# Softmax row-max shift: max rows carried with positive sign, constant key rows made negative, and the combine and hi/lo split rewritten with tensor_reduce

A Trainium2 kernel in raw Bass, reviewed for correctness before it was run.

## The reference

~~~python
import numpy as np
import jax
import jax.numpy as jnp
def _softmax(x, axis=-1):
    return jax.nn.softmax(x, axis=axis)
def _gelu(x):
    return jax.nn.gelu(x, approximate=True)
def _silu(x):
    return jax.nn.silu(x)
def _sigmoid(x):
    return jax.nn.sigmoid(x)
def _layernorm(x, axis=-1, eps=1e-05):
    m = jnp.mean(x, axis=axis, keepdims=True)
    v = jnp.var(x, axis=axis, keepdims=True)
    return (x - m) / jnp.sqrt(v + eps)
def _scatter_add(tgt, idx, src, axis=0):
    return tgt.at[idx].add(src)
def _segment_sum(src, seg, n):
    return jax.ops.segment_sum(src, seg, n)
kernel_name = 'mk_seq_postln_d1_jaxref_r8_d1e1ea'
def setup_inputs(seed: int=0):
    np.random.seed(seed)
    _w = jnp.asarray
    def _L0_attn_setup():
        import jax, jax.numpy as jnp
        import numpy as np
        B, T, C = (2, 256, 256)
        NH = 16
        G = 4
        NKV = NH // G
        HD = C // NH
        BASE = 10000.0
        def _rope(x):
            b, h, t, d = x.shape
            half = d // 2
            theta = 1.0 / BASE ** (jnp.arange(0, half, dtype=jnp.float32) * 2.0 / d)
            ang = jnp.arange(h, dtype=jnp.float32)[:, None] * theta[None, :]
            cos = jnp.cos(ang)[None, :, None, :]
            sin = jnp.sin(ang)[None, :, None, :]
            xs = x.reshape(b, h, t, half, 2)
            x0, x1 = (xs[..., 0], xs[..., 1])
            out = jnp.stack([x0 * cos - x1 * sin, x1 * cos + x0 * sin], axis=-1)
            return out.reshape(b, h, t, d)
        key = jax.random.key(seed)
        ks = jax.random.split(key, 9)
        s = 0.02
        return {'x': jax.random.normal(ks[0], (B, T, C), jnp.float32), 'wq_w': jax.random.normal(ks[1], (C, C), jnp.float32) * s, 'wq_b': jax.random.normal(ks[2], (C,), jnp.float32) * s, 'wk_w': jax.random.normal(ks[3], (C // G, C), jnp.float32) * s, 'wk_b': jax.random.normal(ks[4], (C // G,), jnp.float32) * s, 'wv_w': jax.random.normal(ks[5], (C // G, C), jnp.float32) * s, 'wv_b': jax.random.normal(ks[6], (C // G,), jnp.float32) * s, 'cp_w': jax.random.normal(ks[7], (C, C), jnp.float32) * s, 'cp_b': jax.random.normal(ks[8], (C,), jnp.float32) * s}
    _L0_attn_in = _L0_attn_setup()
    def _L0_ffn_setup():
        import jax, jax.numpy as jnp
        import numpy as np
        TOP_K = 4
        key = jax.random.key(seed)
        ks = jax.random.split(key, 9)
        B, T, D, H, NE = (2, 128, 256, 176, 16)
        s = 0.02
        return {'x': jax.random.normal(ks[0], (B, T, D), jnp.float32), 'gate_w': jax.random.normal(ks[1], (NE, D), jnp.float32) * s, 'gate_b': jax.random.normal(ks[2], (NE,), jnp.float32) * s, 'w1_shared': jax.random.normal(ks[3], (D, H), jnp.float32) * s, 'w2_shared': jax.random.normal(ks[4], (H, D), jnp.float32) * s, 'w3_shared': jax.random.normal(ks[5], (D, H), jnp.float32) * s, 'w1_routed': jax.random.normal(ks[6], (NE, D, H), jnp.float32) * s, 'w2_routed': jax.random.normal(ks[7], (NE, H, D), jnp.float32) * s, 'w3_routed': jax.random.normal(ks[8], (NE, D, H), jnp.float32) * s}
    _L0_ffn_in = _L0_ffn_setup()
    _d = {'L0_attn_x': _L0_attn_in['x'], 'L0_attn_wq_w': _L0_attn_in['wq_w'], 'L0_attn_wq_b': _L0_attn_in['wq_b'], 'L0_attn_wk_w': _L0_attn_in['wk_w'], 'L0_attn_wk_b': _L0_attn_in['wk_b'], 'L0_attn_wv_w': _L0_attn_in['wv_w'], 'L0_attn_wv_b': _L0_attn_in['wv_b'], 'L0_attn_cp_w': _L0_attn_in['cp_w'], 'L0_attn_cp_b': _L0_attn_in['cp_b'], 'L0_ffn_gate_w': _L0_ffn_in['gate_w'], 'L0_ffn_gate_b': _L0_ffn_in['gate_b'], 'L0_ffn_w1_shared': _L0_ffn_in['w1_shared'], 'L0_ffn_w2_shared': _L0_ffn_in['w2_shared'], 'L0_ffn_w3_shared': _L0_ffn_in['w3_shared'], 'L0_ffn_w1_routed': _L0_ffn_in['w1_routed'], 'L0_ffn_w2_routed': _L0_ffn_in['w2_routed'], 'L0_ffn_w3_routed': _L0_ffn_in['w3_routed']}
    _x0 = _d['L0_attn_x']
    _d['L0_attn_x'] = jax.random.normal(jax.random.fold_in(jax.random.key(seed), 1), (2, 1024, 256), dtype=_x0.dtype)
    del _x0
    return _d
def reference(L0_attn_x, L0_attn_wq_w, L0_attn_wq_b, L0_attn_wk_w, L0_attn_wk_b, L0_attn_wv_w, L0_attn_wv_b, L0_attn_cp_w, L0_attn_cp_b, L0_ffn_gate_w, L0_ffn_gate_b, L0_ffn_w1_shared, L0_ffn_w2_shared, L0_ffn_w3_shared, L0_ffn_w1_routed, L0_ffn_w2_routed, L0_ffn_w3_routed):
    def _L0_attn_ref(x, wq_w, wq_b, wk_w, wk_b, wv_w, wv_b, cp_w, cp_b):
        import jax, jax.numpy as jnp
        import numpy as np
        B, T, C = (2, 256, 256)
        NH = 16
        G = 4
        NKV = NH // G
        HD = C // NH
        BASE = 10000.0
        def _rope(x):
            b, h, t, d = x.shape
            half = d // 2
            theta = 1.0 / BASE ** (jnp.arange(0, half, dtype=jnp.float32) * 2.0 / d)
            ang = jnp.arange(h, dtype=jnp.float32)[:, None] * theta[None, :]
            cos = jnp.cos(ang)[None, :, None, :]
            sin = jnp.sin(ang)[None, :, None, :]
            xs = x.reshape(b, h, t, half, 2)
            x0, x1 = (xs[..., 0], xs[..., 1])
            out = jnp.stack([x0 * cos - x1 * sin, x1 * cos + x0 * sin], axis=-1)
            return out.reshape(b, h, t, d)
        b, t, c = x.shape
        q = x @ wq_w.T + wq_b
        k = x @ wk_w.T + wk_b
        v = x @ wv_w.T + wv_b
        q = q.reshape(b, t, NH, HD).transpose(0, 2, 1, 3)
        k = k.reshape(b, t, NKV, HD).transpose(0, 2, 1, 3)
        v = v.reshape(b, t, NKV, HD).transpose(0, 2, 1, 3)
        q = _rope(q)
        k = _rope(k)
        k = jnp.repeat(k, G, axis=1)
        v = jnp.repeat(v, G, axis=1)
        att = jnp.einsum('bhqd,bhkd->bhqk', q, k) / HD ** 0.5
        mask = jnp.tril(jnp.ones((t, t), dtype=bool))
        att = jnp.where(mask[None, None], att, -jnp.inf)
        att = jax.nn.softmax(att, axis=-1)
        y = jnp.einsum('bhqk,bhkd->bhqd', att, v)
        y = y.transpose(0, 2, 1, 3).reshape(b, t, c)
        return y @ cp_w.T + cp_b
    def _L0_ffn_ref(x, gate_w, gate_b, w1_shared, w2_shared, w3_shared, w1_routed, w2_routed, w3_routed):
        import jax, jax.numpy as jnp
        import numpy as np
        TOP_K = 4
        n_experts = w1_routed.shape[0]
        logits = jnp.einsum('ed,btd->bte', gate_w, x)
        scores = jax.nn.sigmoid(logits) + gate_b
        weights, indices = jax.lax.top_k(scores, TOP_K)
        weights = weights / weights.sum(-1, keepdims=True)
        shared_out = jax.nn.silu(x @ w1_shared) * (x @ w3_shared) @ w2_shared
        one_hot = jax.nn.one_hot(indices, n_experts, dtype=x.dtype)
        router_probs = (weights[..., None] * one_hot).sum(-2)
        h1 = jnp.einsum('btd,edc->btec', x, w1_routed)
        h2 = jnp.einsum('btd,edc->btec', x, w3_routed)
        h3 = jax.nn.silu(h1 * h2)
        experts_out = jnp.einsum('btec,ecd->bted', h3, w2_routed)
        routed_out = jnp.einsum('bted,bte->btd', experts_out, router_probs)
        return shared_out + routed_out
    x = L0_attn_x
    x = _layernorm(x + _L0_attn_ref(x, L0_attn_wq_w, L0_attn_wq_b, L0_attn_wk_w, L0_attn_wk_b, L0_attn_wv_w, L0_attn_wv_b, L0_attn_cp_w, L0_attn_cp_b), axis=-1)
    x = _layernorm(x + _L0_ffn_ref(x, L0_ffn_gate_w, L0_ffn_gate_b, L0_ffn_w1_shared, L0_ffn_w2_shared, L0_ffn_w3_shared, L0_ffn_w1_routed, L0_ffn_w2_routed, L0_ffn_w3_routed), axis=-1)
    return x
_drawn_inputs = setup_inputs
def setup_inputs(seed=0):
    import zlib
    import numpy as np
    out = dict(_drawn_inputs(seed))
    spreads = {}
    factors = {'L0_attn_wq_w': 8.0,
     'L0_attn_wq_b': 8.0,
     'L0_attn_wk_w': 8.0,
     'L0_attn_wk_b': 8.0,
     'L0_attn_wv_w': 6.62,
     'L0_attn_wv_b': 7.534,
     'L0_attn_cp_w': 5.026,
     'L0_attn_cp_b': 2.935,
     'L0_ffn_gate_w': 8.0,
     'L0_ffn_gate_b': 8.0,
     'L0_ffn_w1_shared': 4.098,
     'L0_ffn_w2_shared': 4.049,
     'L0_ffn_w3_shared': 4.041,
     'L0_ffn_w1_routed': 8.0,
     'L0_ffn_w2_routed': 8.0,
     'L0_ffn_w3_routed': 8.0}
    for name, (base, spread) in spreads.items():
        noise = np.random.default_rng([zlib.crc32(name.encode()), seed]).standard_normal(out[name].shape)
        drawn = base * np.exp(spread * noise) if base else spread * noise
        out[name] = jnp.asarray(drawn.astype(out[name].dtype))
    for name, factor in factors.items():
        out[name] = (out[name] * factor).astype(out[name].dtype)
    return out
~~~

## The kernel before

This version passed the check below.

Parts that the change does not touch are left out, as marked.

~~~python
from contextlib import ExitStack
import concourse.bass as bass
import numpy as np
from concourse import mybir
F32 = mybir.dt.float32
F32R = mybir.dt.float32r
BF16 = mybir.dt.bfloat16
U16 = mybir.dt.uint16
U32 = mybir.dt.uint32
ALU = mybir.AluOpType
ACT = mybir.ActivationFunctionType
AX_X = mybir.AxisListType.X
P = 128
B, T, C = 2, 1024, 256
NH, G = 16, 4
NKV = NH // G
HD = C // NH
KVW = NKV * HD
KC = C // P
TT = T // P
HALF = 512
NHALF = T // HALF
TH = HALF // P
NE, HID, TOPK = 16, 176, 4
HALL = (NE + 1) * HID
NCH = -(-HALL // P)
NCR = NE * HID // P
LAST = HALL - (NCH - 1) * P
EPS = 1e-5
NEG = -1e30
I32 = mybir.dt.int32
GROUPS = B * T // HALF
PROBROWS = 3 * NE
PAIRS = ((0, 0), (0, 1), (0, 2), (1, 0), (1, 1), (2, 0))
ROWS = len(PAIRS) * HD
MROWS = 2
QROWS = ROWS + MROWS
NSLOT = 3
NPROB = 3
assert NHALF * NKV == TT
NREST = 4
WLOADQ, WLOADK, WLOADS1, WLOADS2 = 2, 5, 3, 4
WARM = 9
NT = B * TT
NX = NE + 1
KA, KB, KB2 = P, HID - P, 64
REG = B * T + P
META = 3 * TOPK
ROW = C + META
NTILE = 2 * -(-(B * T * TOPK // P + NE) // 2)
NRP = NTILE // 2
NSHP = NT // 2
EARLY = 4
NFULL = ((GROUPS - 1) * HALF * TOPK - NE * (P - 1)) // P // 4 * 4
NPAIR = NRP + NSHP
LASTR = EARLY + NRP - 1
MOST = (B * T * TOPK - P) // P + NE
assert MOST == NTILE - 1
ADDER = (("pool", "pool"), ("pe", "pe"), ("pool", "dve"), ("pe", "pool"), ("dve", "pe"), ("pool", "pe"), ("dve", "pe"), ("dve", "pe"))
SUMS = [(n, t) for n in range(NSHP) for t in range(2) if ADDER[n][t] == "pe"]
FIRST_LATE = [s for s in SUMS if s[0] >= 2][0]
POOLED = [(n, t) for n in range(NSHP) for t in range(2) if ADDER[n][t] == "pool"]
POWS_AFTER = {(2, 0): (0, 1), (3, 1): (2, 3), (5, 0): (4,)}
FAR = B * T * TOPK
NXS, NYS, NSEL = 3, 2, 6
NSCAT = 8
PAD0 = 5
HEADGROUPS = [(b, q, g) for b in range(B) for q in range(NHALF) for g in range(NKV)]
NK = len(HEADGROUPS)
# ... lines 70 to 92 left out
S_KINDS = ("proj", "v", "smax", "norm", "cp", "gate", "rank", "list")
T_KINDS = ("wT", "xT", "st", "mrow", "yT", "x1T")
STEPS = [(k, n) for k, (_, q, _) in enumerate(HEADGROUPS) for n in range(len(exp_steps(q)))]
STEP_NO = {s: n for n, s in enumerate(STEPS)}
def last_exp(k):
    return ("st", k, len(exp_steps(HEADGROUPS[k][1])) - 1, G - 1)
ORDER = """
# ... lines 100 to 122 left out
def plan():
    streams = {
        "a": first_items(0), "d": [], "l": [], "e": [("evac", k) for k in range(NK)], "m": [("mrow", k) for k in range(NK)],
        "v": [("pv", k, n) for k, n in STEPS], "n": [("norm", k) for k in range(NK)], "r": [],
        "p": later_items(0) + first_items(1) + later_items(1), "x": [("st", k, n, h) for k, n in STEPS for h in range(G)],
# ... lines 128 to 144 left out
LASTU = [("wU", s) for s in range(10, NX)]
# ... lines 146 to 152 left out
              [("counts", 1)], [("tiles", 1)], [("list", 1)]]
    return steps
SEQ = plan()
STEPS_LATE = rows_steps()
LATE = [item for step in STEPS_LATE for item in step]
SLOTS = dict(zip([(i, second) for i in range(-2, 2) for second in range(2)] + [(2, 0), (3, 0), (3, 1), (4, 0), (5, 0), (6, 0)],
                 STEPS_LATE))
def late(i, second):
    return SLOTS.get((i, second), [])
def count(*kinds):
    return {item: n + 1 for n, item in enumerate(i for i in SEQ + LATE if i[0] in kinds)}
S_NO, T_NO = count(*S_KINDS), count(*T_KINDS)
LAST_NORM = [i for i in SEQ if i[0] == "norm"][-1]
BEFORE_LATE = {"S": sum(i[0] in S_KINDS for i in SEQ), "T": sum(i[0] in T_KINDS for i in SEQ)}
PV_NO, EVAC_NO = count("pv"), count("evac")
PROJ_NO, CP_NO, LN_NO = count("proj"), count("cp"), count("ln")
SEL_NO = {item: n + 1 for n, item in enumerate(
    i for i in SEQ if i[0] == "st" and i[3] == G - 1 and exp_steps(HEADGROUPS[i[1]][1])[i[2]][2])}
LASTCP = ("cp", B - 1, TT - 1)
UNDER = 5
LAST_AT = {-2: LASTU[0:1], -1: LASTU[1:3], 0: LASTU[3:UNDER], 1: LASTU[UNDER:]}
LOWS_AFTER = {1: LASTU[0:1], 2: LASTU[1:2], 3: LASTU[2:]}
BASE, TOP = 16512, 229344
CONSTS, MASKS = 15, 10
ONES_PAIR = 1.0019378662109375
QAT = (1, 2, 0)
BOUNDED = "counted on the chip from 16 experts and 80 tiles"
WORDER = [i[1:] for i in SEQ if i[0] == "wsplit"]
AORDER = [u for u in WORDER if u[0] != "wB"]
BORDER = [u for u in WORDER if u[0] == "wB"]
def attention_moe(nc, x, wq_w, wq_b, wk_w, wk_b, wv_w, wv_b, cp_w, cp_b, gate_w, gate_b,
                  w1_shared, w2_shared, w3_shared, w1_routed, w2_routed, w3_routed,
                  rot_q, rot_k, expert_of, iota_e, out):
    xs_dram = nc.dram_tensor("xs_scratch", (NX * REG, ROW), F32, kind="Internal").ap()
    y4_dram = nc.dram_tensor("y4_scratch", (FAR, C), F32, kind="Internal").ap()
    ctx = ExitStack()
    with ctx:
        def sem(name):
            return ctx.enter_context(nc.semaphore(name))
        def pb(name, shape, dt=F32, stack=ctx):
            return stack.enter_context(nc.psum_tensor(name, shape, dt))
        place = [BASE]
        def sb(name, shape, dt=F32):
            width = 2 if dt is BF16 else 4
            size = -(-int(np.prod(shape[1:])) * width // 32) * 32
            t = nc.alloc_sbuf_tensor_at(name, shape, dt, offset=place[0])
            place[0] += size
            assert place[0] <= TOP, name
            return t
# ... lines 202 to 216 left out
        base = sb("base", [P, NE])
        jcol = sb("jcol", [P, 1])
        j128 = sb("j128", [P, 1])
        lg = sb("lg", [P, TH, NE])
        top = sb("top", [P, TH, 8])
        idx = sb("idx", [P, TH, 8], U32)
        hit = sb("hit", [P, TH, TOPK, NE])
        pick = sb("pick", [P, TH, NE], BF16)
        tsum = sb("tsum", [P, TH, 1])
        trec = sb("trec", [P, TH, 1])
        slotf = sb("slotf", [P, TH, NE])
        slots = sb("slots", [P, TH, TOPK])
        slotu = sb("slotu", [P, GROUPS, TH, TOPK], U32)
        nt = sb("nt", [P, 4, NE])
        er = sb("er", [P, 4])
        nu = sb("nu", [P, NE + 1])
        du = sb("du", [P, NE])
        rep = sb("rep", [P, 2, P])
        E_b = sb("E_b", [P, NTILE])
        EI = sb("EI", [1, NTILE], I32)
        RI = sb("RI", [1, NTILE], I32)
        BI = sb("BI", [1, NE], I32)
        MX = sb("MX", [P, 2, G, TH])
        M2 = sb("M2", [P, MROWS, G * TH], BF16)
        MT = sb("MT", [MROWS * G * TH, P], BF16)
        st1 = sb("st1", [P, 6])
        mv1 = sb("mv1", [P, 3, 2])
        ve1 = sb("ve1", [P, 3, 1])
        rs1 = sb("rs1", [P, 3, 1])
        sh1 = sb("sh1", [P, 3, 1])
        prs = sb("prs", [P, 2, 2, TOPK])
        sel = sb("sel", [P, NSEL, 2, 2])
        dst = sb("dst", [P, NSEL, 2], U32)
        st2 = sb("st2", [P, 2, 6])
        mv2 = sb("mv2", [P, NSHP, 2, 2])
        ve2 = sb("ve2", [P, NSHP, 2])
        rs2 = sb("rs2", [P, NSHP, 2])
        sh2 = sb("sh2", [P, NSHP, 2])
        work = place[0]
        xh = sb("xh", [P, 2, 2, KC, P], F32R)
        xl = sb("xl", [P, 2, 2, KC, P], F32R)
        h1 = sb("h1", [P, 2, HID])
        z = sb("z", [P, 2, HID])
        t_ = sb("t", [P, 2, HID])
        w_ = sb("w", [P, 2, 2 * P])
        gh = sb("gh", [P, 2, 2, 2, P], F32R)
        gl = sb("gl", [P, 2, 2, 2, P], F32R)
        x1L = sb("x1L", [P, 2, KC, P])
        work_end = place[0]
        place[0] = work
        prob = sb("prob", [P, NPROB, G, HALF])
        place[0] = max(place[0], work_end)
        at_wA = place[0]
        wA = sb("wA", [P, NX, 2, C], F32R)
# ... lines 271 to 303 left out
        KS = [sb("KS0", [QROWS, NKV, T], BF16)]
        V = [sb("V0", [P, TT, NKV, 2 * HD])]
# ... lines 306 to 309 left out
        QS = sb("QS", [QROWS, NSLOT, 2 * G, HALF], BF16)
        KS.append(sb("KS1", [QROWS, NKV, T], BF16))
        V.append(sb("V1", [P, TT, NKV, 2 * HD]))
        y = [sb("y0", [P, TH, C])]
        O = sb("O", [P, 2, HALF])
# ... lines 315 to 412 left out
        ID, WT, DT = slice(C, C + TOPK), slice(C + TOPK, C + 2 * TOPK), slice(C + 2 * TOPK, ROW)
# ... lines 414 to 431 left out
        def _(sp):
# ... lines 433 to 443 left out
            def keys_part(b, half, part):
                c = slice(half * HALF, (half + 1) * HALF)
                sp.wait_ge((s_part1, s_part2, s_part3)[part], PROJ_NO[("proj", b, 0, half)])
                if (part, half) == (0, 0):
                    sp.wait_ge(s_ones[b], 2)
                for a, pair in enumerate(PAIRS):
                    if pair[1] == part:
                        sp.dma_start(KS[b][a * HD:(a + 1) * HD, :, c], kp[:, part, c]).then_inc(s_kload[b][half], 16)
            def queries_part(s, part):
                b, q, g = HEADGROUPS[2 * s]
# ... lines 454 to 479 left out
            def freed(u):
                if u == ("wB", 0, 3):
                    sp.wait_ge(s_wzero, 1)
                    sp.wait_ge(s_part3, len(PROJ_NO))
                    sp.wait_ge(s_Sfree, max(S_NO[("v", B - 1)], S_NO[("proj", B - 1, KC, 1)]))
                    sp.wait_ge(s_Tfree, T_NO[("wT", 3)])
                elif u == ("wU", 1):
# ... lines 487 to 496 left out
            def run(item):
# ... lines 498 to 504 left out
                elif kind == "qload":
# ... lines 506 to 515 left out
                    if s == 3:
                        sp.wait_ge(s_const, CONSTS)
                        sp.dma_start(xs_dram[NE * REG:NE * REG + NE * P, :].rearrange("(m p) c -> p m c", p=P),
                                     padrow[:, :].unsqueeze(1).to_broadcast([P, NE, ROW])).then_inc(s_pad, 16)
                elif kind == "mrow":
                    k = item[1]
                    sp.wait_ge(s_Tfree, T_NO[item])
# ... lines 523 to 578 left out
            sp.wait_ge(s_out, 16 * NSHP)
        @block.gpsimd
        def _(pool):
            chain = [0]
# ... lines 583 to 586 left out
            for m in (ident, ident_b, mask_b, padrow):
                nc.gpsimd.memset(m[:, :], 0.0).then_inc(s_const, 1)
            for m in (tri_b, ones_b):
                nc.gpsimd.memset(m[:, :], 1.0).then_inc(s_const, 1)
            pool.wait_ge(s_const, 6)
            for m in (ident, ident_b):
                nc.gpsimd.affine_select(out=m[:, :], in_=m[:, :], compare_op=ALU.not_equal, fill=1.0, base=0,
                                        pattern=[[-1, P]], channel_multiplier=1).then_inc(s_const, 1)
            nc.gpsimd.affine_select(out=mask_b[:, :], in_=mask_b[:, :], compare_op=ALU.is_ge, fill=NEG, base=0,
                                    pattern=[[-1, P]], channel_multiplier=1).then_inc(s_const, 1)
            nc.gpsimd.affine_select(out=tri_b[:, :], in_=tri_b[:, :], compare_op=ALU.is_ge, fill=0.0, base=-1,
                                    pattern=[[1, P]], channel_multiplier=-1).then_inc(s_const, 1)
            nc.gpsimd.memset(eps_pow[:, :], -0.5).then_inc(s_const, 1)
            nc.gpsimd.memset(padrow[:, ID], -1.0).then_inc(s_const, 1)
            pool.dma_start(cp_n[:, :, :], cp_w.rearrange("(m p) c -> p m c", p=P)).then_inc(s_wload2, 16)
            pool.dma_start(cpb_b[:, :], cp_b.partition_broadcast(P)).then_inc(s_wload2, 16)
            pool.dma_start(gb_b[:, :], gate_b.partition_broadcast(P)).then_inc(s_wload2, 16)
            pool.dma_start(iota_b[:, :], iota_e.partition_broadcast(P)).then_inc(s_wload2, 16)
            nc.gpsimd.iota(x1row[:, :, DT], pattern=[[P * TOPK, NT], [1, TOPK]], base=-FAR, channel_multiplier=TOPK,
                           allow_small_or_imprecise_dtypes=True).then_inc(s_const, 1)
            nc.gpsimd.iota(jcol[:, :], pattern=[[0, 1]], base=0, channel_multiplier=1,
                           allow_small_or_imprecise_dtypes=True).then_inc(s_const, 1)
            nc.gpsimd.iota(j128[:, :], pattern=[[0, 1]], base=0, channel_multiplier=P,
                           allow_small_or_imprecise_dtypes=True).then_inc(s_const, 1)
            nc.gpsimd.memset(KS[1][:, :, :].bitcast(F32), ONES_PAIR).then_inc(s_ones[1], 1)
            nc.gpsimd.memset(V[1][:, :, :, HD:2 * HD], 1.0).then_inc(s_ones[1], 1)
            def scatter_rows(b, q, n):
                h = b * NHALF + q
                i, k = divmod(n, TOPK)
                if n == 0:
                    pool.wait_ge(s_slot, h + 1)
                    pool.wait_ge(s_const, CONSTS)
                nc.gpsimd.indirect_dma_start(
                    xs_dram, bass.IndirectOffsetOnAxis(ap=slotu[:, h, i, k:k + 1], axis=0),
                    x1row[:, tile_of(b, q * TH + i), :], None, bounds_check=NX * REG - 1,
                    oob_is_err=False).then_inc(s_scat[h], 16)
            def run(item):
                kind = item[0]
                if kind == "split":
                    _, b, m, half = item
                    n = PROJ_NO[("proj", b, m, half)] - 1
                    rows = KVW if m == 0 else P
                    part = (kp if m == 0 else qp[:, m - 1, :, :])[:, :, half * HALF:(half + 1) * HALF]
                    pool.wait_ge(s_part2, n + 1)
                    nc.gpsimd.tensor_tensor(part[:, 2, :], rest[0:rows, n % NREST, :], part[:, 1, :], ALU.subtract).then_inc(s_part3, 1)
                elif kind == "norm":
                    b, i = divmod(item[1], NHALF * NKV)
                    if item[1] == 0:
                        pool.wait_ge(s_wload2, 16 * WLOADS2)
                    if i == 0:
                        pool.wait_ge(s_T, T_NO[("xT", b, KC - 1, NHALF - 1)])
                    row = x1[:, tile_of(b, i), :]
                    nc.gpsimd.tensor_tensor(row, row, cpb_b[:, :], ALU.add).then_inc(s_res, 1)
                elif item in SEL_NO:
                    _, k, n, _ = item
                    pool.wait_ge(s_Tfree, T_NO[item])
                    blk = prob[:, (PV_NO[("pv", k, n)] - 1) % NPROB, :, 0:P]
                    nc.gpsimd.affine_select(out=blk, in_=blk, compare_op=ALU.is_ge, fill=0.0, base=0,
                                            pattern=[[0, G], [1, P]], channel_multiplier=-1).then_inc(s_diag, 1)
                elif kind == "cp":
                    n = CP_NO[item] - 1
                    pool.wait_ge(s_var, n + 1)
                    nc.gpsimd.tensor_tensor(rs1[:, n % 3, :], ve1[:, n % 3, :], eps_pow[:, 0:1], ALU.pow).then_inc(s_rs1, 1)
                    pool.wait_ge(s_rs1, n + 1)
                    nc.gpsimd.tensor_scalar(sh1[:, n % 3, :], mv1[:, n % 3, 0:1], rs1[:, n % 3, 0:1], -1.0,
                                            ALU.mult, ALU.mult).then_inc(s_rstd, 1)
                elif kind == "wzero":
                    pool.wait_ge(s_part3, len(PROJ_NO))
                    pool.wait_ge(s_Sfree, max(S_NO[("v", B - 1)], S_NO[("proj", B - 1, KC, 1)]))
                    nc.gpsimd.memset(wB_raw[:, :, :], 0.0).then_inc(s_wzero, 1)
                elif kind == "wsplit":
                    u = item[1:]
# ... lines 659 to 661 left out
                    hi, lo, raw = weight_part(u)
                    nc.gpsimd.tensor_tensor(lo, raw, hi.bitcast(F32), ALU.subtract).then_inc(s_wlo, 1)
                elif kind == "scat":
                    scatter_rows(*item[1:])
            for item in SEQ:
                run(item)
            pool.wait_ge(s_pv, len(PV_NO))
            nc.gpsimd.memset(w_[:, :, :], 0.0).then_inc(s_gzero, 1)
            for n in range(TH):
                run(("cp", B - 1, TT - TH + n))
                for u in LOWS_AFTER.get(n, ()):
                    pool.wait_ge(s_whi2, LASTU.index(u) + 1)
                    hi, lo, raw = weight_part(u)
                    nc.gpsimd.tensor_tensor(lo, raw, hi.bitcast(F32), ALU.subtract).then_inc(s_wlo2, 1)
            def send(n):
                pool.wait_ge(s_sel, n + 1)
                for t, s in enumerate((s_y0, s_y1)):
                    if 2 * n + t == MOST:
                        return
                    pool.wait_ge(s, EARLY + n + 1)
                    nc.gpsimd.indirect_dma_start(
                        y4_dram, bass.IndirectOffsetOnAxis(ap=dst[:, n % NSEL, t:t + 1], axis=0),
                        ys[:, n % NYS, t, :], None, bounds_check=FAR - 1, oob_is_err=False).then_inc(s_ysc[n % NYS], 16)
            for n in range(NSCAT):
                scatter_rows(B - 1, NHALF - 1, n)
# ... lines 687 to 690 left out
            def token_rows(n, t):
                i = 2 * n + t
                pool.wait_ge((s_y4a, s_y4b)[t][n], 16)
                link(nc.gpsimd.tensor_tensor(y4[:, i, 0:2, :], y4[:, i, 0:2, :], y4[:, i, 2:4, :], ALU.add))
                link(nc.gpsimd.tensor_tensor(y4[:, i, 0, :], y4[:, i, 0, :], y4[:, i, 1, :], ALU.add))
                if n >= EARLY:
                    pool.wait_ge((s_y0, s_y1)[t], n + NRP + 1)
                nc.gpsimd.tensor_tensor(x1[:, i, :], x1[:, i, :], y4[:, i, 0, :], ALU.add).then_inc(s_added, 1)
            def rstd(n):
                pool.wait_ge(s_var2, n + 1)
                nc.gpsimd.tensor_tensor(rs2[:, n, :], ve2[:, n, :], eps_pow[:, 0:2], ALU.pow).then_inc(s_rstd2, 1)
            for n, t in POOLED:
                token_rows(n, t)
# ... lines 704 to 708 left out
        def _(act):
# ... lines 710 to 715 left out
            def run(item):
# ... lines 717 to 749 left out
                elif kind == "xT":
                    _, b, k, half = item
                    if b and (k, half) == (0, 0):
                        act.wait_ge(s_S, max(S_NO[("v", b - 1)], S_NO[("proj", b - 1, KC, 1)]))
                    act.wait_ge(s_T, T_NO[item])
                    nc.scalar.copy(xT[:, k, half * HALF:(half + 1) * HALF], ps).then_inc(s_Tfree, 1)
# ... lines 756 to 868 left out
                    run(item)
                if 0 <= i < NPAIR:
                    split_gated(i)
                if 0 <= i + 1 < NPAIR:
                    tanh(i + 1)
                for item in late(i, 1):
                    run(item)
                for u in LAST_AT.get(i, ()):
                    act.wait_ge(s_w[u], 32)
                    hi, lo, raw = weight_part(u)
                    nc.scalar.copy(hi, raw).then_inc(s_whi2, 1)
            for n in range(NSHP):
                act.wait_ge(s_shift, n + 1)
                for t in range(2):
                    row = x1[:, 2 * n + t, :]
                    nc.scalar.activation(row, sum_bank(n, t) if (n, t) in SUMS else row, ACT.Identity, scale=rs2[:, n, t:t + 1],
                                         bias=sh2[:, n, t:t + 1]).then_inc(s_norm2, 1)
        @block.vector
        def _(dve):
            chain = [0]
            def link(ins):
                chain[0] += 1
                ins.then_inc(s_dve, 1)
                dve.wait_ge(s_dve, chain[0])
            nc.vector.memset(KS[0][:, :, :].bitcast(F32), ONES_PAIR).then_inc(s_ones[0], 1)
            nc.vector.memset(V[0][:, :, :, HD:2 * HD], 1.0).then_inc(s_ones[0], 1)
            nc.vector.memset(one16[:, :], 1.0)
            nc.vector.memset(nu[:, :], 0.0)
            def route_hits(tiles):
                idf = x1row[:, tiles, ID]
                link(nc.vector.tensor_tensor(
                    hit[:, :, :, :], iota_b[:, :].unsqueeze(1).unsqueeze(1).to_broadcast([P, TH, TOPK, NE]),
                    idf.unsqueeze(3).to_broadcast([P, TH, TOPK, NE]), ALU.is_equal))
                with nc.allow_low_precision("0 or 1 and their sums below 2, exact in bf16"):
                    nc.vector.tensor_reduce(out=pick[:, :, :], in_=hit[:, :, :, :].rearrange("p i k e -> p i e k"),
                                            op=ALU.add, axis=AX_X).then_inc(s_pick, 1)
            def route_shares(tiles):
                link(nc.vector.tensor_reduce(out=tsum[:, :, 0], in_=top[:, :, 0:TOPK], op=ALU.add, axis=AX_X))
                link(nc.vector.reciprocal(trec[:, :, :], tsum[:, :, :]))
                nc.vector.scalar_tensor_tensor(out=x1row[:, tiles, WT], in0=top[:, :, 0:TOPK], scalar=0.5,
                                               in1=trec[:, :, :].to_broadcast([P, TH, TOPK]), op0=ALU.mult, op1=ALU.mult)
            def run(item):
                kind = item[0]
                if kind in S_KINDS:
                    dve.wait_ge(s_S, S_NO[item])
                    ps = psR if item in LATE else psS[:, (S_NO[item] - 1) % 4, :]
                if item == ("v", 0):
                    dve.wait_ge(s_wload1, 16 * WLOADS1)
                    dve.wait_ge(s_ones[0], 2)
                    dve.wait_ge(s_wload2, 16 * WLOADS2)
                    nc.vector.tensor_scalar(m128[:, :], iota_b[:, :], float(P), None, ALU.mult)
                    nc.vector.tensor_scalar(base[:, :], iota_b[:, :], float(REG), None, ALU.mult)
                    nc.vector.tensor_scalar(regb[:, :], iota_b[:, :], float(REG), None, ALU.mult)
                    link(nc.vector.tensor_scalar(gb_b[:, :], gb_b[:, :], 0.5, None, ALU.add))
                elif item == ("v", 1):
                    dve.wait_ge(s_ones[1], 2)
                if kind == "proj":
                    _, b, m, half = item
                    n = PROJ_NO[item] - 1
                    rows = KVW if m == 0 else P
                    part = (kp if m == 0 else qp[:, m - 1, :, :])[:, :, half * HALF:(half + 1) * HALF]
                    bias = bk[:, 0:1] if m == 0 else bq[:, m - 1:m]
                    dve.wait_ge(s_part1, n + 1)
                    if n >= NREST:
                        dve.wait_ge(s_part3, n - NREST + 1)
                    nc.vector.scalar_tensor_tensor(out=rest[0:rows, n % NREST, :], in0=ps[0:rows, 0:HALF], scalar=bias,
                                                   in1=part[:, 0, :], op0=ALU.add, op1=ALU.subtract).then_inc(s_Sfree, 1)
                elif kind == "v":
                    b = item[1]
                    nc.vector.tensor_tensor(V[b][:, :, :, 0:HD], ps[:, 0:HALF].rearrange("p (i v d) -> p i v d", i=TT, v=NKV),
                                            bv_b[:, :].rearrange("p (v d) -> p v d", v=NKV).unsqueeze(1)
                                            .to_broadcast([P, TT, NKV, HD]), ALU.add).then_inc(s_Sfree, 1)
                elif kind == "smax":
                    _, k, n = item
                    q = HEADGROUPS[k][1]
                    i, heads, cols, dist, c0 = max_units(q)[n]
                    if n == 0 and k:
                        dve.wait_ge(s_m2, k)
                    src = ps[:, 0:len(heads) * dist].rearrange("p (h n) -> p h n", h=len(heads))[:, :, 0:cols]
                    nc.vector.tensor_reduce(out=MX[:, c0 // HALF, heads[0]:heads[-1] + 1, i - TH * q], in_=src, op=ALU.max,
                                            axis=AX_X).then_inc(s_Sfree, 1)
                    if n == len(max_units(q)) - 1:
                        dve.wait_ge(s_Sfree, S_NO[item])
                        mx = MX[:, 0, :, :].rearrange("p h i -> p (h i)")
                        if q:
                            link(nc.vector.tensor_tensor(mx, mx, MX[:, 1, :, :].rearrange("p h i -> p (h i)"), ALU.max))
                        link(nc.vector.tensor_scalar(M2[:, 0, :], mx, -1.0, None, ALU.mult))
                        nc.vector.scalar_tensor_tensor(out=M2[:, 1, :], in0=mx, scalar=-1.0, in1=M2[:, 0, :],
                                                       op0=ALU.mult, op1=ALU.subtract).then_inc(s_m2, 1)
                elif kind == "norm":
                    k = item[1]
                    b, q, g = HEADGROUPS[k]
                    if g == 0 and k >= 2 * NKV:
                        dve.wait_ge(s_T, T_NO[("yT", b - 1, q * TH + TH - 1)])
                    if k:
                        dve.wait_ge(s_Sfree, S_NO[("norm", k - 1)])
                    ps = ps[:, 0:HALF].rearrange("p (i h w) -> p i h w", i=TH, h=G)
                    rc4 = rc[:, :].rearrange("p (i h a) -> p i h a", i=TH, a=1)
                    link(nc.vector.reciprocal(rc4, ps[:, :, :, HD:HD + 1]))
                    nc.vector.tensor_tensor(y[q][:, :, g * KVW:(g + 1) * KVW].rearrange("p i (h d) -> p i h d", h=G),
                                            ps[:, :, :, 0:HD], rc4.to_broadcast([P, TH, G, HD]), ALU.mult).then_inc(s_Sfree, 1)
                elif kind == "cp":
                    _, b, i = item
                    n = CP_NO[item] - 1
                    if n >= 2:
                        dve.wait_ge(s_x1, n - 1)
                    dve.wait_ge(s_res, b * TT + i + 1)
                    nc.vector.tensor_tensor(r[:, n % 2, :], ps[:, 0:C], x1[:, tile_of(b, i), :], ALU.add).then_inc(s_Sfree, 1)
                    dve.wait_ge(s_Sfree, S_NO[item])
                    link(nc.vector.bn_stats(st1[:, :], r[:, n % 2, :]))
                    link(nc.vector.bn_aggr(mv1[:, n % 3, :], st1[:, :]))
                    nc.vector.tensor_scalar(ve1[:, n % 3, :], mv1[:, n % 3, 1:2], EPS, None, ALU.add).then_inc(s_var, 1)
                elif kind == "gate":
                    src = ps[:, C:C + TH * NE] if item in LATE else ps[:, 0:TH * NE]
                    nc.vector.tensor_copy(lg[:, :, :], src.rearrange("p (i e) -> p i e", i=TH)).then_inc(s_Sfree, 1)
                elif kind == "route":
# ... lines 985 to 989 left out
                    link(nc.vector.scalar_tensor_tensor(
                        out=lg[:, :, :], in0=lg[:, :, :], scalar=0.5,
                        in1=gb_b[:, :].unsqueeze(1).to_broadcast([P, TH, NE]), op0=ALU.mult, op1=ALU.add))
                    for i in range(TH):
                        last = nc.vector.max(out=top[:, i, :], in_=lg[:, i, :])
                    link(last)
                    for i in range(TH):
# ... lines 997 to 1010 left out
                elif kind == "rank":
# ... lines 1012 to 1016 left out
                    link(nc.vector.tensor_tensor(hit[:, :, :, :], hit[:, :, :, :],
                                                 slotf[:, :, :].unsqueeze(2).to_broadcast([P, TH, TOPK, NE]), ALU.mult))
                    link(nc.vector.tensor_reduce(out=slots[:, :, :], in_=hit[:, :, :, :], op=ALU.add, axis=AX_X))
                    nc.vector.tensor_copy(slotu[:, h, :, :], slots[:, :, :]).then_inc(s_slot, 1)
                    if item[1] == B - 1 and item not in LATE:
# ... lines 1022 to 1029 left out
                elif kind == "wlow":
# ... lines 1031 to 1033 left out
                    nc.vector.tensor_tensor(wB[part[0], part[1], :], wB_raw[part[0], part[1], :],
                                            wBt[KB2:P, 0:u[2] - u[1], :].bitcast(F32),
                                            ALU.subtract).then_inc(s_wlob, 1)
            def tile_counts(rest_of):
                if rest_of:
                    dve.wait_ge(s_Sfree, S_NO[("rank", B - 1, NHALF - 1)])
                    nc.vector.tensor_copy(BI[:, :], base[0:1, :]).then_inc(s_bi, 1)
                link(nc.vector.scalar_tensor_tensor(out=slotf[:, 0, :], in0=base[:, :], scalar=0.0 if rest_of else 1.0 - P,
                                                    in1=regb[:, :], op0=ALU.add, op1=ALU.subtract))
                many = hit[:, :, :, :].rearrange("p i k m -> p (i k) m")
                link(nc.vector.tensor_tensor(many, slotf[:, 0, :].unsqueeze(2).to_broadcast([P, NE, NE]),
                                             m128[:, :].unsqueeze(1).to_broadcast([P, NE, NE]), ALU.is_gt))
                link(nc.vector.tensor_reduce(out=nt[:, 0, :], in_=many, op=ALU.add, axis=AX_X))
                if rest_of:
                    link(nc.vector.tensor_tensor(nt[:, 0, :], nt[:, 0, :], nu[:, 0:NE], ALU.add))
                link(nc.vector.tensor_tensor_scan(nt[:, 1, :], one16[:, :], nt[:, 0, :], 0.0, ALU.mult, ALU.add))
            def tile_rows(rest_of):
                link(nc.vector.tensor_scalar(nt[:, 2, :], nt[:, 1, :], jcol[:, 0:1], None, ALU.is_le))
# ... lines 1052 to 1072 left out
            def low_rows(m):
                dve.wait_ge(s_xh, m + 1)
                nc.vector.tensor_tensor(xl[:, m % 2, :, :, :], psX[:, :, :, :], xh[:, m % 2, :, :, :].bitcast(F32),
                                        ALU.subtract).then_inc(s_xl, 1)
            def product(m):
                dve.wait_ge(s_h1, m + 1)
                if m:
                    dve.wait_ge(s_g, m)
                nc.vector.tensor_tensor(z[:, :, :], h1[:, :, :], psH[:, :, HID:2 * HID], ALU.mult).then_inc(s_z, 1)
            def gated(m):
                dve.wait_ge(s_tanh, m + 1)
# ... lines 1084 to 1090 left out
                nc.vector.scalar_tensor_tensor(out=w_[:, :, KA + KB2:KA + KB2 + KB], in0=t_[:, :, KA:HID], scalar=1.0,
                                               in1=z[:, :, KA:HID], op0=ALU.add, op1=ALU.mult).then_inc(s_g, 1)
            def low_gated(m):
                dve.wait_ge(s_gh, m + 1)
                nc.vector.tensor_tensor(gl[:, m % 2, :, :, :], psG[:, :, :, :], gh[:, m % 2, :, :, :].bitcast(F32),
                                        ALU.subtract).then_inc(s_gl, 1)
            def match(n):
                j = n % NSEL
# ... lines 1099 to 1110 left out
                link(nc.vector.tensor_reduce(out=sel[:, j, :, :], in_=prs[:, :, :, :], op=ALU.add, axis=AX_X))
                nc.vector.tensor_scalar(dst[:, j, :], sel[:, j, :, 1], float(FAR), None, ALU.add).then_inc(s_sel, 1)
            def scaled(m):
                if not shared(m):
# ... lines 1115 to 1120 left out
                for t, s in enumerate((s_y0, s_y1)):
                    row = x1[:, 2 * n + t, :]
                    nc.vector.scalar_tensor_tensor(out=row, in0=psY[:, t, 0:C], scalar=0.5, in1=row,
                                                   op0=ALU.mult, op1=ALU.add).then_inc(s, 1)
            for i in range(-2, NPAIR + 2):
                if 0 <= i < NPAIR:
# ... lines 1127 to 1145 left out
            def token_sums(n):
                for t in range(2):
                    i = 2 * n + t
                    row = x1[:, i, :]
                    if ADDER[n][t] == "pe":
                        dve.wait_ge(s_sum, max(SUMS.index(u) for u in SUMS if u[0] == n) + 1)
                        row = sum_bank(n, t)
                    elif ADDER[n][t] == "pool":
# ... lines 1154 to 1163 left out
                link(last)
                nc.vector.tensor_scalar(ve2[:, n, :], mv2[:, n, :, 1], EPS, None, ALU.add).then_inc(s_var2, 1)
            def shifts(n):
                dve.wait_ge(s_rstd2, n + 1)
                nc.vector.scalar_tensor_tensor(out=sh2[:, n, :], in0=mv2[:, n, :, 0], scalar=-1.0, in1=rs2[:, n, :],
                                               op0=ALU.mult, op1=ALU.mult).then_inc(s_shift, 1)
            dve.wait_ge(s_y0, NPAIR)
            dve.wait_ge(s_y1, NPAIR)
# ... lines 1172 to 1177 left out
        def _(pe):
# ... lines 1179 to 1188 left out
            def run(item):
# ... lines 1190 to 1245 left out
                elif kind == "mrow":
                    pe.wait_ge(s_m2, item[1] + 1)
                    nc.tensor.transpose(ps[0:MROWS * G * TH, :].bitcast(BF16)[:, 0:P], M2[:, :, :].rearrange("p s r -> p (s r)"),
                                        ident_b[:, :]).then_inc(s_T, 1)
# ... lines 1250 to 1290 left out
                elif kind == "proj":
                    _, b, m, half = item
                    rows = KVW if m == 0 else P
                    wT = wkT if m == 0 else wqT[:, :, (m - 1) * P:m * P]
                    pe.wait_ge(s_Tfree, max(T_NO[("xT", b, KC - 1, half)], T_NO[("wT", 1)]))
                    for k in range(KC):
                        last = mm(ps[0:rows, 0:HALF], wT[:, k, :],
# ... lines 1298 to 1315 left out
                elif kind == "cp":
                    _, b, i = item
                    pe.wait_ge(s_Tfree, max(T_NO[("yT", b, i)], T_NO[("wT", 3)]))
                    for k in range(KC):
                        last = mm(ps[:, 0:C], yT[:, i % 2, k, :], cpT[:, k, :], start=(k == 0), stop=(k == KC - 1))
# ... lines 1321 to 1393 left out
            def up(m):
                if m == 0:
                    pe.wait_ge(s_wlo, 1 + max(AORDER.index(u) for u in (("wU", 0), ("wA", 0, 3))))
                    pe.wait_ge(s_wlob, 1)
                if m == EARLY:
# ... lines 1399 to 1469 left out
_INS = ['L0_attn_x', 'L0_attn_wq_w', 'L0_attn_wq_b', 'L0_attn_wk_w', 'L0_attn_wk_b', 'L0_attn_wv_w', 'L0_attn_wv_b',
# ... lines 1471 to 1489 left out
def kernel(**inputs):
# ... lines 1491 to 1496 left out
    for name, a in [(n, _np.ascontiguousarray(inputs[n])) for n in _INS] + shape_constants():
# ... lines 1498 to 1500 left out
        args.append(nc.dram_tensor(f"in_{name}_dram", a.shape, _mybir.dt.from_np(a.dtype), kind="ExternalInput").ap())
    args.append(nc.dram_tensor("out_0_dram", (B * T, C), _mybir.dt.float32, kind="ExternalOutput").ap())
# ... lines 1503 to 1506 left out
~~~

## The change

The softmax shift travels through the score matmul as two extra bf16 rows: the row maximum split into a high and a low part on the query side, against constant rows on the key side. The change moves the minus sign to the key side, filling those rows through `MINUS_ONES`, so the maximum no longer has to be negated. One reduction over both key halves then writes the bf16 high part directly, and a second keeps the fp32 maximum in `mrow`. The low part is one subtraction, and a linked step leaves the VectorE chain of each second-half headgroup.

~~~diff
--- before.py
+++ after.py
@@ -173,9 +173,9 @@
 LAST_AT = {-2: LASTU[0:1], -1: LASTU[1:3], 0: LASTU[3:UNDER], 1: LASTU[UNDER:]}
 LOWS_AFTER = {1: LASTU[0:1], 2: LASTU[1:2], 3: LASTU[2:]}
 BASE, TOP = 16512, 229344
 CONSTS, MASKS = 15, 10
-ONES_PAIR = 1.0019378662109375
+MINUS_ONES = -1.0019378662109375
 QAT = (1, 2, 0)
 BOUNDED = "counted on the chip from 16 experts and 80 tiles"
 WORDER = [i[1:] for i in SEQ if i[0] == "wsplit"]
 AORDER = [u for u in WORDER if u[0] != "wB"]
@@ -237,8 +237,9 @@
         RI = sb("RI", [1, NTILE], I32)
         BI = sb("BI", [1, NE], I32)
         MX = sb("MX", [P, 2, G, TH])
         M2 = sb("M2", [P, MROWS, G * TH], BF16)
+        mrow = sb("mrow", [P, G * TH])
         MT = sb("MT", [MROWS * G * TH, P], BF16)
         st1 = sb("st1", [P, 6])
         mv1 = sb("mv1", [P, 3, 2])
         ve1 = sb("ve1", [P, 3, 1])
@@ -607,9 +608,9 @@
             nc.gpsimd.iota(jcol[:, :], pattern=[[0, 1]], base=0, channel_multiplier=1,
                            allow_small_or_imprecise_dtypes=True).then_inc(s_const, 1)
             nc.gpsimd.iota(j128[:, :], pattern=[[0, 1]], base=0, channel_multiplier=P,
                            allow_small_or_imprecise_dtypes=True).then_inc(s_const, 1)
-            nc.gpsimd.memset(KS[1][:, :, :].bitcast(F32), ONES_PAIR).then_inc(s_ones[1], 1)
+            nc.gpsimd.memset(KS[1][:, :, :].bitcast(F32), MINUS_ONES).then_inc(s_ones[1], 1)
             nc.gpsimd.memset(V[1][:, :, :, HD:2 * HD], 1.0).then_inc(s_ones[1], 1)
             def scatter_rows(b, q, n):
                 h = b * NHALF + q
                 i, k = divmod(n, TOPK)
@@ -889,9 +890,9 @@
             def link(ins):
                 chain[0] += 1
                 ins.then_inc(s_dve, 1)
                 dve.wait_ge(s_dve, chain[0])
-            nc.vector.memset(KS[0][:, :, :].bitcast(F32), ONES_PAIR).then_inc(s_ones[0], 1)
+            nc.vector.memset(KS[0][:, :, :].bitcast(F32), MINUS_ONES).then_inc(s_ones[0], 1)
             nc.vector.memset(V[0][:, :, :, HD:2 * HD], 1.0).then_inc(s_ones[0], 1)
             nc.vector.memset(one16[:, :], 1.0)
             nc.vector.memset(nu[:, :], 0.0)
             def route_hits(tiles):
@@ -948,14 +949,12 @@
                     nc.vector.tensor_reduce(out=MX[:, c0 // HALF, heads[0]:heads[-1] + 1, i - TH * q], in_=src, op=ALU.max,
                                             axis=AX_X).then_inc(s_Sfree, 1)
                     if n == len(max_units(q)) - 1:
                         dve.wait_ge(s_Sfree, S_NO[item])
-                        mx = MX[:, 0, :, :].rearrange("p h i -> p (h i)")
-                        if q:
-                            link(nc.vector.tensor_tensor(mx, mx, MX[:, 1, :, :].rearrange("p h i -> p (h i)"), ALU.max))
-                        link(nc.vector.tensor_scalar(M2[:, 0, :], mx, -1.0, None, ALU.mult))
-                        nc.vector.scalar_tensor_tensor(out=M2[:, 1, :], in0=mx, scalar=-1.0, in1=M2[:, 0, :],
-                                                       op0=ALU.mult, op1=ALU.subtract).then_inc(s_m2, 1)
+                        halves = MX[:, 0:q + 1, :, :].rearrange("p s h i -> p (h i) s")
+                        nc.vector.tensor_reduce(out=mrow[:, :], in_=halves, op=ALU.max, axis=AX_X)
+                        link(nc.vector.tensor_reduce(out=M2[:, 0, :], in_=halves, op=ALU.max, axis=AX_X))
+                        nc.vector.tensor_tensor(M2[:, 1, :], mrow[:, :], M2[:, 0, :], ALU.subtract).then_inc(s_m2, 1)
                 elif kind == "norm":
                     k = item[1]
                     b, q, g = HEADGROUPS[k]
                     if g == 0 and k >= 2 * NKV:
~~~

## The check

The check is the build for the chip, then a run in the instruction-level simulator with its race detector on. The run must end, and the outputs must be finite and agree with the reference within bounds. The ways it can end:

A. it passes
B. a data race: two accesses to the same memory (SBUF, PSUM or DRAM) that nothing orders, a PSUM bank conflict among them
C. a semaphore race: a wait that different increments can meet, or an increment or clear that is not ordered with a wait and can change what the wait sees
D. deadlock or hang: instructions wait on each other for ever, whether the build finds the cycle, the simulator stops, or the run times out
E. NaN or inf turns up in an output or on the way
F. wrong values: finite, but they differ from the reference by more than the check allows
G. a read of memory that was never written or still holds another tile's data, or an access out of bounds
H. the build refuses the kernel: no space, an operand or instruction that the hardware rules do not allow, or a check of the builder such as low-precision accumulation
I. the chip stops the program with an error

## The review, before the run

**The constant in the key rows (least trust).** `KS` is `[QROWS, NKV, T]` in BF16 and is filled through `.bitcast(F32)`, so each fp32 word holds two neighbouring tokens.
- The old 1.0019378662109375 is 1 + 16256/2^23, bits 0x3F803F80. Both halves are 0x3F80, which is bf16 1.0.
- `MINUS_ONES = -1.0019378662109375` flips only bit 31 and gives 0xBF803F80. The high half is −1.0, but the low half is still +1.0.
- A pair of minus ones is 0xBF80BF80, which is −(1 + 49024/2^23) = −1.0058441162109375.

Key loads overwrite rows `a * HD:(a + 1) * HD`, that is 0 to 95. Rows 96 and 97 keep the fill in both `KS[0]` and `KS[1]`. With T innermost, odd tokens get score − max and even tokens get score + max. That is not a per-row constant, so normalisation does not cancel it. Even keys gain a factor exp(2·max), and the attention is wrong for nearly every row.

**Finite or not.**
- q and k entries have std about 0.16·16 = 2.56, so q·k/4 over 16 dims has std about 6.6.
- There are about 16.8 million causal pairs, half with an even key. A tail estimate puts the largest even-key score near 43 to 46.
- fp32 exp overflows above 88.7, so an even key that is its row's maximum needs only 44.4.
- P·V overflows somewhat earlier, near 43.6, because |V| reaches several units. A row whose maximum is at an odd key can still overflow through a large even key.
- The expected number of overflowing rows is about one to two. One inf in `prob` makes the ones columns of `V` sum to inf. Then `reciprocal` gives 0 and inf·0 is NaN in `y`. Overflow is therefore likelier than not, but close.

**`mrow` ordering.** The first `tensor_reduce` into `mrow` has no increment. The second is linked, and the subtraction follows that wait. VectorE is in order, and the kernel already relies on this form in `last = nc.vector.max(...)` then `link(last)`. The next write to `mrow` is behind `dve.wait_ge(s_m2, k)`, which covers the previous subtraction. Safe.

**`MX`.** All its writers increment `s_Sfree`, and `dve.wait_ge(s_Sfree, S_NO[item])` precedes both reads. `0:q + 1` reads only the first half for q = 0, so no unwritten half is touched. In `"p s h i -> p (h i) s"`, h and i merge with unit step, so the output is 16 wide and the reduced axis has size 1 or 2. Safe.

**`M2`.** PE reads it after `s_m2` reaches k+1, and there is still exactly one increment per headgroup. The order against the previous transpose rests on the same waits as before; the removed `link` took no part in it. The chain counter follows the actual links, so its waits stay consistent.

**Numerics of the split.** The high part is the maximum rounded to bf16 and the low part is the rounded remainder. With true −1 key rows this would equal the old form.

**Build rules.** `mrow` takes 64 bytes per partition. The limit is asserted against `TOP`, and the full layout is not visible. The bf16 output of `tensor_reduce` with `ALU.max` has no `allow_low_precision` around it, while the bf16 add into `pick` does. A max accumulates no rounding error, so a refusal is unlikely, though not excluded.

**Semaphores and deadlock.** `s_ones[b]` still gets two increments per batch. No cross-engine wait or count changed.

Chances: A 1%, B 2%, C 1%, D 1%, E 59%, F 29%, G 1%, H 5%, I 1%.

Forecast: E

## The result

The version produced NaN or inf.

~~~text
NonfiniteError: dt.float32@psT_set+512:[[1536, 128], [1, 512]]_acted has 62 nonfinite elements, 0.0946044921875%
~~~

## The repair

A later version passed the same check. Against the failing version:

~~~diff
--- before.py
+++ after.py
@@ -168,19 +168,19 @@
 PROJ_NO, CP_NO, LN_NO = count("proj"), count("cp"), count("ln")
 SEL_NO = {item: n + 1 for n, item in enumerate(
     i for i in SEQ if i[0] == "st" and i[3] == G - 1 and exp_steps(HEADGROUPS[i[1]][1])[i[2]][2])}
 LASTCP = ("cp", B - 1, TT - 1)
 UNDER = 5
 LAST_AT = {-2: LASTU[0:1], -1: LASTU[1:3], 0: LASTU[3:UNDER], 1: LASTU[UNDER:]}
 LOWS_AFTER = {1: LASTU[0:1], 2: LASTU[1:2], 3: LASTU[2:]}
 BASE, TOP = 16512, 229344
 CONSTS, MASKS = 15, 10
-MINUS_ONES = -1.0019378662109375
+MINUS_ONES = -1.0058441162109375
 QAT = (1, 2, 0)
 BOUNDED = "counted on the chip from 16 experts and 80 tiles"
 WORDER = [i[1:] for i in SEQ if i[0] == "wsplit"]
 AORDER = [u for u in WORDER if u[0] != "wB"]
 BORDER = [u for u in WORDER if u[0] == "wB"]
 def attention_moe(nc, x, wq_w, wq_b, wk_w, wk_b, wv_w, wv_b, cp_w, cp_b, gate_w, gate_b,
                   w1_shared, w2_shared, w3_shared, w1_routed, w2_routed, w3_routed,
                   rot_q, rot_k, expert_of, iota_e, out):
     xs_dram = nc.dram_tensor("xs_scratch", (NX * REG, ROW), F32, kind="Internal").ap()
~~~

## Why

**The lines.** `KS` is declared `[QROWS, NKV, T]` in BF16 and filled as fp32 words:

- `nc.vector.memset(KS[0][:, :, :].bitcast(F32), MINUS_ONES)`
- `nc.gpsimd.memset(KS[1][:, :, :].bitcast(F32), MINUS_ONES)`

T is innermost, so each word holds the bf16 values of two neighbouring tokens. The key loads overwrite rows 0 to 95 (six pairs of 16 rows). Rows 96 and 97 keep the fill and multiply the two parts of the row maximum.

**The bits.** The old constant 1.0019378662109375 is 1 + 16256/2^23, bits 0x3F803F80, two bf16 values of +1.0. The change put a minus sign before that number. This sets bit 31 only and gives 0xBF803F80: the high half is −1.0 and the low half is still +1.0. One token of each pair therefore gets score − max, the other score + max. With the low half at the lower address, the second group is the even tokens.

**How the message follows.** `M2` now carries the maximum without negation. For half the keys the exponent is score + max instead of score − max. fp32 exp overflows above about 88.7, so any such key whose score exceeds 88.7 − max becomes inf.

The operand in the message is 128 by 512. 62 of 65536 is 0.0946044921875 %, as printed. It lies in `psT_set`, by its name the PSUM set of the `T_KINDS`, which include the "st" score tiles, and "_acted" points to a ScalarE result. The earliest such result that this fault can reach is the exp of the scores. Those lines are left out, so that reading is an inference. The checker stopped there, before the ones columns of `V`, the reciprocal or the layernorm could matter.

**The repair.** One line changes: `MINUS_ONES = -1.0058441162109375`. This is −(1 + 49024/2^23), bits 0xBF80BF80, which is −1.0 in both halves. Every key now gets score − max, and the check finds no inf. It is a cure: the sign error is gone for every key, and nothing is clamped or masked.

The rest of the change is unaltered in the passing version and had no part in the failure. That covers `mrow`, the two `tensor_reduce` calls over `halves`, the bf16 output of the second without `allow_low_precision`, and the removed `link`.

**Not settled.**
- Which headgroup, head and key block the tile belongs to.
- Why one tile has 62 overflows when independent inputs would give very few. A possible cause lies in the reference: `wq_w` is drawn from `ks[1]` of `jax.random.split(key, 9)`, and `L0_attn_x` from `jax.random.fold_in(jax.random.key(seed), 1)`. If the JAX setting makes these the same key and the draws agree by flat index, the first 256 tokens of batch 0 equal the rows of `wq_w` up to scale. Query entry t of token t would then be about 0.16 · 256 = 41, and those scores would be far larger. Not run.

## On a chip

The fault would do harm on a chip too: the bit pattern comes from the code alone, so half the keys would be weighted by exp(score + max) and the attention of nearly every row would be wrong even where nothing overflows. Whether the chip's exp gives inf at the same inputs is not settled by anything shown; the wrong weights do not depend on it.

## The review in hindsight

The forecast was right, and the step that decided it was converting the constant to bits: "gives 0xBF803F80. The high half is −1.0, but the low half is still +1.0." It also gave the value that the repair uses, −1.0058441162109375.

The weak step is the size of the effect: "The expected number of overflowing rows is about one to two." The message shows 62 nonfinite elements in a single 128 by 512 operand. Only 64 of its 128 keys carry the wrong sign, and scores of both signs make it unlikely that one query accounts for them all, so several queries probably overflow there. The estimate assumed that `x` and `wq_w` are independent and that every query entry has std 2.56. It did not look at how `setup_inputs` draws them, `wq_w` from `ks[1]` and `x` from `fold_in(..., 1)` of the same seed. That low estimate is why F kept 29 % and E only 59 %.

The worry over the bf16 `tensor_reduce` with `ALU.max` came to nothing: the same lines are in the version that passed.

## What to carry to other kernels

When a memset writes packed narrow values through a wider bitcast, treat the constant as a bit pattern: write out the hex of every lane after any edit. Negating the wide float flips the sign of the top lane only. When a softmax shift changes sign or side, check that each key position really receives minus the maximum, since a shift that varies by key does not cancel in the normalisation and can overflow exp.
